# A change to a kernel

A Trainium2 kernel in Tile for eight cores. Each change is traced through the code before it is run; then its result is given, and at the end why.

## The inputs

From the reference program:

~~~python
kernel_name = 'mk_prb_d1_jaxref_r8_dfd5ea'
~~~

The reference program's inputs, by name, type and shape, before any split over the cores:

~~~text
L0_attn_hidden_states: bfloat16 [1, 2048, 128]
L0_attn_Wq: bfloat16 [128, 1024]
L0_attn_Wk: bfloat16 [128, 1024]
L0_attn_Wv: bfloat16 [128, 1024]
L0_attn_Wo: bfloat16 [1024, 128]
L0_attn_rel_emb: bfloat16 [32, 16]
L0_ffn_router_w: bfloat16 [128, 14]
L0_ffn_w1: bfloat16 [14, 128, 256]
L0_ffn_b1: bfloat16 [14, 256]
L0_ffn_w2: bfloat16 [14, 256, 128]
L0_ffn_b2: bfloat16 [14, 128]
~~~

## The kernel

This version passes the check below. Lines that stand in the diff are not repeated here, as marked.

~~~python
# ... lines 1 to 17 stand in the diff
def _bucket(rel):
    n = abs(rel)
    starts = [0, 1, 2, 3, 4, 5, 6, 7, 8, 12, 16, 23, 32, 46, 64, 91]
# ... lines 21 to 30 stand in the diff
    out_d = outs[0][0]
    Wq, Wk, Wv, Wo = (ins["L0_attn_W" + c] for c in "qkvo")
    rel = ins["L0_attn_rel_emb"]
# ... lines 34 to 39 stand in the diff
    from contextlib import ExitStack
    with ExitStack() as ctx:
        const = ctx.enter_context(tc.sbuf_pool(name="const", bufs=1))
# ... lines 43 to 151 stand in the diff
                kt = 2 * j + kk
                for h in range(2):
                    hp = slice(64 * h, 64 * h + 64)
                    nc.tensor.matmul(
                        s[:, h, kk * 256 : kk * 256 + 256],
                        lhsT=kT[hp, kt * 128 : kt * 128 + 128],
                        rhs=qT[hp, c * 256 : c * 256 + 256],
                        start=True, stop=True, skip_group_check=True,
# ... lines 160 to 166 stand in the diff
                    v = p[:, :, kk * 256 : kk * 256 + 256]
                    nc.vector.tensor_tensor(v, v, strip[:, :, 128 - 128 * kk : 384 - 128 * kk], ALU.mult)
            elif j == c - 1:
                v = p[:, :, 256:384]
                nc.vector.tensor_tensor(v, v, strip[:, :, 256:384], ALU.mult)
            elif j == c + 1:
# ... lines 173 to 179 stand in the diff
                    d = kt - (2 * c + qq)
                    vv = v1 if abs(d) <= 1 else (vL if d < 0 else vR)
# ... lines 182 to 196 stand in the diff
            nc.vector.tensor_tensor(oo[:], o[0][:], o1[:], ALU.add)
            z = oo[:, :, :, 64]
            rz = work.tile([128, 2, 2], F32, name="rz", tag="rz")
# ... lines 200 to 351 stand in the diff
~~~

## The check

Each version is built for the chip and then run in the instruction-level simulator with its race detector on. The run must end, and the outputs must be finite and agree with the reference within bounds. A version can fail by a data race, a semaphore race, a deadlock, NaN or inf, wrong values, a read of memory that it has not written, or a refusal by the build. The simulator fills memory that was never written with NaN and refuses most reads of bytes that still belong to an earlier tile. Tile gives a tile its slot at its first write; tiles of one tag take their slots in the order in which the code first writes them, while other ready work may be reordered; a deadlock over slots is found when the kernel is built.

## Change 1, to the kernel above

~~~diff
--- before.py
+++ after.py
@@ -1,17 +1,21 @@
 import numpy as np
+import ml_dtypes
 import concourse.bass as bass
 import concourse.tile as tile
 from concourse import mybir
 ACT = mybir.ActivationFunctionType
 ALU = mybir.AluOpType
 AX = mybir.AxisListType
+ET = mybir.EngineType
 F32 = mybir.dt.float32
 BF16 = mybir.dt.bfloat16
+I32 = mybir.dt.int32
 NT = 16
 NCH = 8
 NJ = 8
 NE = 14
 L = 512
+W = 258
 GROUPS = [list(range(8))]
 def input_shard_spec():
     return {}
@@ -21,10 +25,11 @@
     b = sum(1 for s in starts if n >= s) - 1
     return b + (16 if rel > 0 else 0)
 def _onehot():
-    oh = np.zeros((32, L), np.float32)
+    oh = np.zeros((32, L + 32), np.float32)
     for i in range(L):
         oh[_bucket(255 - i), i] = 1.0
-    return oh
+    oh[:, L:] = np.eye(32)
+    return oh.astype(ml_dtypes.bfloat16)
 def kernel(tc: tile.TileContext, ins: dict, outs: list) -> None:
     nc = tc.nc
     x_d = ins["L0_attn_hidden_states"][0]
@@ -34,6 +39,7 @@
     rw, w1, b1, w2, b2 = (ins["L0_ffn_" + n] for n in ("router_w", "w1", "b1", "w2", "b2"))
     oh_d = nc.inline_tensor(_onehot(), name="bucket_onehot")
     ident_d = nc.inline_tensor(np.eye(128, dtype=np.float32), name="ident_f32")
+    identb_d = nc.inline_tensor(np.eye(128).astype(ml_dtypes.bfloat16), name="ident_bf16")
     iota_d = nc.inline_tensor(np.tile(100.0 - np.arange(NE, dtype=np.float32), (128, 1)), name="iota_desc")
     skew_d = nc.dram_tensor("skew_scratch", [2, 128, L], BF16)
     oh_s = nc.dram_tensor("onehot_scratch", [NE, 256], BF16)
@@ -43,109 +49,130 @@
         work = ctx.enter_context(tc.sbuf_pool(name="work", bufs=3))
         ps_s = ctx.enter_context(tc.psum_pool(name="ps_s", bufs=2))
         ps_o = ctx.enter_context(tc.psum_pool(name="ps_o", bufs=1))
-        ps_m = ctx.enter_context(tc.psum_pool(name="ps_m", bufs=2))
-        pid_sp = nc.sync.partition_id()
-        pid_act = nc.scalar.partition_id()
+        ps_a = ctx.enter_context(tc.psum_pool(name="ps_a", bufs=1))
+        ps_b = ctx.enter_context(tc.psum_pool(name="ps_b", bufs=1))
+        ctx.enter_context(tc.manual_schedule(engines={ET.PE, ET.Activation, ET.SP}))
         x_sb = const.tile([128, NT, 128], BF16, name="x_sb")
         xv = x_d.rearrange("(t p) d -> p t d", p=128)
-        nc.sync.dma_start(out=x_sb[:, 0:4, :], in_=xv[:, 0:4, :])
         wq = const.tile([128, 128], BF16, name="wq")
         wk = const.tile([128, 128], BF16, name="wk")
         wv = const.tile([128, 128], BF16, name="wv")
         wo = const.tile([128, 128], BF16, name="wo")
-        rele = const.tile([32, 16], BF16, name="rele")
+        rel2 = const.tile([32, 2], BF16, name="rel2")
+        ident = const.tile([128, 128], BF16, name="ident")
         ident_f = const.tile([128, 128], F32, name="ident_f")
-        oh = const.tile([32, L], F32, name="oh")
+        oh = const.tile([32, L + 32], BF16, name="oh")
         iota = const.tile([128, NE], F32, name="iota")
         xo = const.tile([128, 2, 128], BF16, name="xo")
-        nc.gpsimd.dma_start(out=ident_f[:], in_=ident_d[:, :])
-        nc.gpsimd.dma_start(out=oh[:], in_=oh_d[:, :])
-        nc.scalar.dma_start(out=wk[:], in_=Wk[:, bass.ds(pid_act * 128, 128)])
-        nc.sync.dma_start(out=x_sb[:, 4:8, :], in_=xv[:, 4:8, :])
-        nc.scalar.dma_start(out=wq[:], in_=Wq[:, bass.ds(pid_act * 128, 128)])
-        nc.sync.dma_start(out=x_sb[:, 8:16, :], in_=xv[:, 8:16, :])
-        nc.scalar.dma_start(out=wv[:], in_=Wv[:, bass.ds(pid_act * 128, 128)])
-        rel2 = const.tile([32, 2], BF16, name="rel2")
-        nc.sync.dma_start(out=rel2[:], in_=rel[:, bass.ds(pid_sp * 2, 2)], allow_slow_non_contiguous=True)
-        nc.sync.dma_start(out=wo[:], in_=Wo[bass.ds(pid_sp * 128, 128), :])
-        nc.sync.dma_start(out=xo[:], in_=x_d[bass.ds(pid_sp * 256, 256), :].rearrange("(t p) d -> p t d", p=128))
         rw_sb = const.tile([128, NE], BF16, name="rw_sb")
         b1_sb = const.tile([NE, 256], BF16, name="b1_sb")
         b2_sb = const.tile([NE, 128], BF16, name="b2_sb")
         w1_sb = const.tile([128, NE, 256], BF16, name="w1_sb")
         w2_sb = const.tile([128, NE, 2, 128], BF16, name="w2_sb")
-        nc.sync.dma_start(out=rw_sb[:], in_=rw[:, :])
+        nc.sync.dma_start(out=x_sb[:, 0:2, :], in_=xv[:, 0:2, :])
+        nc.sync.dma_start(out=x_sb[:, 2:4, :], in_=xv[:, 2:4, :])
+        pid_act = nc.scalar.partition_id()
+        nc.scalar.dma_start(out=wk[:], in_=Wk[:, bass.ds(pid_act * 128, 128)])
+        nc.scalar.dma_start(out=wq[:], in_=Wq[:, bass.ds(pid_act * 128, 128)])
+        nc.gpsimd.dma_start(out=ident[:], in_=identb_d[:, :])
+        nc.gpsimd.dma_start(out=oh[:], in_=oh_d[:, :])
+        pid_sp = nc.sync.partition_id()
+        nc.sync.dma_start(out=rel2[:], in_=rel[:, bass.ds(pid_sp * 2, 2)], allow_slow_non_contiguous=True)
+        nc.sync.dma_start(out=x_sb[:, 4:8, :], in_=xv[:, 4:8, :])
+        nc.sync.dma_start(out=wv[:], in_=Wv[:, bass.ds(pid_sp * 128, 128)])
+        nc.sync.dma_start(out=x_sb[:, 8:12, :], in_=xv[:, 8:12, :])
+        nc.sync.dma_start(out=x_sb[:, 12:16, :], in_=xv[:, 12:16, :])
+        nc.gpsimd.dma_start(out=ident_f[:], in_=ident_d[:, :])
         nc.gpsimd.dma_start(out=iota[:], in_=iota_d[:, :])
-        nc.sync.dma_start(out=b1_sb[:], in_=b1[:, :])
-        nc.sync.dma_start(out=b2_sb[:], in_=b2[:, :])
-        nc.sync.dma_start(out=w1_sb[:], in_=w1.rearrange("e d f -> d e f"))
-        nc.sync.dma_start(out=w2_sb[:], in_=w2.rearrange("e (t p) d -> p e t d", p=128))
-        ident = const.tile([128, 128], BF16, name="ident")
-        nc.vector.tensor_copy(ident[:], ident_f[:])
-        oh_b = const.tile([32, L], BF16, name="oh_b")
-        nc.gpsimd.tensor_copy(oh_b[:], oh[:])
-        recv = [const.tile([128, 8, 260], BF16, name=f"recv{c}") for c in range(NCH)]
+        def late_loads():
+            nc.sync.dma_start(out=wo[:], in_=Wo[bass.ds(pid_sp * 128, 128), :])
+            nc.sync.dma_start(out=xo[:], in_=x_d[bass.ds(pid_sp * 256, 256), :].rearrange("(t p) d -> p t d", p=128))
+            nc.sync.dma_start(out=rw_sb[:], in_=rw[:, :])
+            nc.sync.dma_start(out=b1_sb[:], in_=b1[:, :])
+            nc.sync.dma_start(out=b2_sb[:], in_=b2[:, :])
+            nc.sync.dma_start(out=w1_sb[:], in_=w1.rearrange("e d f -> d e f"))
+            nc.sync.dma_start(out=w2_sb[:], in_=w2.rearrange("e (t p) d -> p e t d", p=128))
+        recv = [const.tile([128, 8, W], BF16, name=f"recv{c}") for c in range(NCH)]
         mrecv = const.tile([128, 8, 256], BF16, name="mrecv")
         cc = ctx.enter_context(
             tc.collective(replica_groups=GROUPS, shared_outs=[r[:] for r in recv] + [mrecv[:]], sems=NCH + 1)
         )
         def ln_stats(src, n, nm):
-            st = work.tile([128, n, 6], F32, name="st_" + nm, tag="st")
-            mv = work.tile([128, n, 2], F32, name="mv_" + nm, tag="mv")
+            st = const.tile([128, n, 6], F32, name="st_" + nm)
+            mv = const.tile([128, n, 2], F32, name="mv_" + nm)
             for t in range(n):
                 nc.vector.bn_stats(st[:, t, :], src[:, t, :])
+            for t in range(n):
                 nc.vector.bn_aggr(mv[:, t, :], st[:, t, :])
-            ve = work.tile([128, n], F32, name="ve_" + nm, tag="ve")
-            nc.vector.tensor_scalar(ve[:], mv[:, :, 1], 1e-5, None, ALU.add)
-            lnv = work.tile([128, n], F32, name="lnv_" + nm, tag="lnv")
-            nc.scalar.activation(lnv[:], ve[:], ACT.Ln)
-            rs = work.tile([128, n], F32, name="rs_" + nm, tag="rs")
-            nc.scalar.activation(rs[:], lnv[:], ACT.Exp, scale=-0.5)
-            return mv, rs
+            v = const.tile([128, n], F32, name="v_" + nm)
+            y = const.tile([128, n], F32, name="y_" + nm)
+            t1 = const.tile([128, n], F32, name="t_" + nm)
+            nc.vector.tensor_scalar(v[:], mv[:, :, 1], 1e-5, None, ALU.add)
+            nc.vector.tensor_scalar(y[:].bitcast(I32), v[:].bitcast(I32), -0.5, 1597463007.0, ALU.mult, ALU.add)
+            for _ in range(3):
+                nc.vector.scalar_tensor_tensor(t1[:], y[:], -0.5, y[:], ALU.mult, ALU.mult)
+                nc.vector.tensor_tensor(t1[:], t1[:], v[:], ALU.mult)
+                nc.vector.scalar_tensor_tensor(y[:], t1[:], 1.5, y[:], ALU.add, ALU.mult)
+            nb = const.tile([128, n], F32, name="nb_" + nm)
+            nc.vector.scalar_tensor_tensor(nb[:], mv[:, :, 0], -1.0, y[:], ALU.mult, ALU.mult)
+            return y, nb
         xnT = const.tile([128, NT, 128], BF16, name="xnT")
         qT = const.tile([128, 2048], BF16, name="qT")
         kT = const.tile([128, 2048], BF16, name="kT")
         v1 = const.tile([128, NT, 2, 65], BF16, name="v1")
         vL = const.tile([128, NT, 2, 65], BF16, name="vL")
         vR = const.tile([128, NT, 2, 65], BF16, name="vR")
-        nc.gpsimd.memset(v1[:], 1.0)
+        nc.gpsimd.memset(v1[:, :, :, 64:65], 1.0)
         strip = const.tile([128, 2, 384], BF16, name="strip")
         u_sb = const.tile([128, 2, L], BF16, name="u_sb")
         ends = const.tile([128, 2, 2], F32, name="ends")
-        def bias_setup():
-            nmax = work.tile([128, 2], F32, name="nmax")
+        nmax = const.tile([128, 2], F32, name="nmax")
+        def bias_mm(h):
+            ps = (ps_a if h == 0 else ps_b).tile([128, 512], F32, name="ps_u", tag="m")
+            nc.tensor.matmul(ps[:], lhsT=rel2[:, h : h + 1].to_broadcast([32, 128]), rhs=oh[:, 0:L], start=True, stop=True)
+            return ps
+        def bias_max():
+            pm = ps_o.tile([128, 2, 32], F32, name="pm", tag="o0")
             for h in range(2):
-                ps = ps_m.tile([128, 512], F32, name="ps_u", tag="m")
-                nc.tensor.matmul(ps[:], lhsT=rel2[:, h : h + 1].to_broadcast([32, 128]), rhs=oh_b[:], start=True, stop=True)
-                nc.vector.tensor_reduce(nmax[:, h : h + 1], ps[:], AX.X, ALU.max, negate=True)
-                nc.scalar.activation(u_sb[:, h, :], ps[:], ACT.Exp, bias=nmax[:, h : h + 1])
-                nc.vector.tensor_copy(ends[:, h, 0:1], u_sb[:, h, 510:511])
-                nc.vector.tensor_copy(ends[:, h, 1:2], u_sb[:, h, 0:1])
-                nc.sync.dma_start(out=skew_d[h, :, :], in_=u_sb[:, h, :])
-                flat = skew_d[h, :, :].flatten()
-                src = flat[127 : 127 + 128 * (L - 1)].rearrange("(p m) -> p m", p=128)[:, 0:384]
-                nc.sync.dma_start(out=strip[:, h, :], in_=src)
-        def group(g):
-            mv, rs = ln_stats(x_sb[:, 4 * g : 4 * g + 4, :], 4, f"g{g}")
-            pt = ps_m.tile([128, 4, 128], BF16, name="pt", tag="m")
-            for t in range(4):
-                xn = work.tile([128, 128], BF16, name="xn", tag="xn")
-                nc.vector.tensor_scalar(xn[:], x_sb[:, 4 * g + t, :], mv[:, t, 0:1], rs[:, t : t + 1], ALU.subtract, ALU.mult)
-                nc.tensor.transpose(pt[:, t, :], xn[:], ident[:])
-            nc.vector.tensor_copy(xnT[:, 4 * g : 4 * g + 4, :], pt[:])
-            rhs = xnT[:, 4 * g : 4 * g + 4, :]
-            for w, dst in ((wk, kT), (wq, qT)):
-                pp = ps_m.tile([128, 512], F32, name="pp", tag="m")
-                nc.tensor.matmul(pp[:], lhsT=w[:], rhs=rhs, start=True, stop=True)
-                nc.vector.tensor_copy(dst[:, g * 512 : (g + 1) * 512], pp[:])
-            pv = ps_m.tile([128, 4, 2, 64], F32, name="pv", tag="m")
-            for t in range(4):
-                nc.tensor.matmul(pv[:, t, :, :], lhsT=xnT[:, 4 * g + t, :], rhs=wv[:], start=True, stop=True, skip_group_check=True)
-            sl = slice(4 * g, 4 * g + 4)
+                nc.tensor.matmul(pm[:, h, :], lhsT=rel2[:, h : h + 1].to_broadcast([32, 128]), rhs=oh[:, L : L + 32], start=True, stop=True, skip_group_check=True)
+            nc.vector.tensor_reduce(nmax[:], pm[:], AX.X, ALU.max, negate=True)
+        def bias_exp(h, ps):
+            nc.scalar.activation(u_sb[:, h, :], ps[:], ACT.Exp, bias=nmax[:, h : h + 1])
+            nc.gpsimd.tensor_copy(ends[:, h, 0:1], u_sb[:, h, 510:511])
+            nc.gpsimd.tensor_copy(ends[:, h, 1:2], u_sb[:, h, 0:1])
+            nc.sync.dma_start(out=skew_d[h, :, :], in_=u_sb[:, h, :])
+        def bias_strip(h):
+            flat = skew_d[h, :, :].flatten()
+            src = flat[127 : 127 + 128 * (L - 1)].rearrange("(p m) -> p m", p=128)[:, 0:384]
+            nc.sync.dma_start(out=strip[:, h, :], in_=src)
+        def g_norm(t0, n, nm, eng):
+            y, nb = ln_stats(x_sb[:, t0 : t0 + n, :], n, nm)
+            xn = const.tile([128, n, 128], BF16, name="xn_" + nm)
+            for t in range(n):
+                e = eng[t % len(eng)]
+                e.tensor_scalar(xn[:, t, :], x_sb[:, t0 + t, :], y[:, t : t + 1], nb[:, t : t + 1], ALU.mult, ALU.add)
+            return xn
+        def g_trans(t0, n, xn, pool):
+            pt = pool.tile([128, n, 128], BF16, name="pt", tag="m")
+            for t in range(n):
+                nc.tensor.transpose(pt[:, t, :], xn[:, t, :], ident[:])
+            nc.vector.tensor_copy(xnT[:, t0 : t0 + n, :], pt[:])
+        def g_proj(t0, n, w, dst, pool, on_act=False):
+            pp = pool.tile([128, n * 128], F32, name="pp", tag="m")
+            nc.tensor.matmul(pp[:], lhsT=w[:], rhs=xnT[:, t0 : t0 + n, :], start=True, stop=True)
+            if on_act:
+                nc.scalar.copy(dst[:, t0 * 128 : (t0 + n) * 128], pp[:])
+            else:
+                nc.vector.tensor_copy(dst[:, t0 * 128 : (t0 + n) * 128], pp[:])
+        def g_v(t0, n, pool):
+            pv = pool.tile([128, n, 2, 64], F32, name="pv", tag="m")
+            for t in range(n):
+                nc.tensor.matmul(pv[:, t, :, :], lhsT=xnT[:, t0 + t, :], rhs=wv[:], start=True, stop=True, skip_group_check=True)
+            sl = slice(t0, t0 + n)
             nc.vector.tensor_copy(v1[:, sl, :, 0:64], pv[:])
             for h in range(2):
-                nc.gpsimd.tensor_scalar(vL[:, sl, h, :], v1[:, sl, h, :], ends[:, h, 0:1], None, ALU.mult)
-                nc.gpsimd.tensor_scalar(vR[:, sl, h, :], v1[:, sl, h, :], ends[:, h, 1:2], None, ALU.mult)
+                nc.gpsimd.tensor_scalar(vL[:, sl, h, :], v1[:, sl, h, :], ends[:, h, 0:1], 1.0, ALU.mult, ALU.mult)
+                nc.gpsimd.tensor_scalar(vR[:, sl, h, :], v1[:, sl, h, :], ends[:, h, 1:2], 1.0, ALU.mult, ALU.mult)
         def qk(c, j):
             s = ps_s.tile([128, 2, 512], F32, name="s", tag="s")
             for kk in range(2):
@@ -160,7 +187,7 @@
                     )
             return s
         def softexp(c, j, s):
-            p = work.tile([128, 2, 512], BF16, name="p", tag="p", bufs=4)
+            p = work.tile([128, 2, 512], BF16, name="p", tag="p", bufs=14)
             nc.scalar.activation(p[:], s[:], ACT.Exp)
             if j == c:
                 for kk in range(2):
@@ -173,7 +200,7 @@
                 v = p[:, :, 128:256]
                 nc.vector.tensor_tensor(v, v, strip[:, :, 0:128], ALU.mult)
             return p
-        def av(c, j, p, o):
+        def av(c, j, p, o, first, last):
             for kk in range(2):
                 kt = 2 * j + kk
                 for qq in range(2):
@@ -182,15 +209,16 @@
                     for h in range(2):
                         for half in range(2):
                             rp = slice(64 * half, 64 * half + 64)
-                            first = kt == 0 and qq == 0 and h == 0
-                            last = kt == NT - 1
                             nc.tensor.matmul(
                                 o[half][:, qq, h, :],
                                 lhsT=p[rp, h, kk * 256 + qq * 128 : kk * 256 + qq * 128 + 128],
                                 rhs=vv[rp, kt, h, :],
-                                start=first, stop=last, skip_group_check=True,
+                                start=first and kk == 0 and qq == 0 and h == 0,
+                                stop=last and kk == 1,
+                                skip_group_check=True,
                             )
-        def finish(c, o):
+        fin = {}
+        def finish1(c, o):
             o1 = work.tile([128, 2, 2, 65], F32, name="o1", tag="o1")
             nc.vector.tensor_copy(o1[:], o[1][:])
             oo = work.tile([128, 2, 2, 65], F32, name="oo", tag="oo")
@@ -200,152 +228,261 @@
             nc.vector.reciprocal(rz[:], z)
             on = work.tile([128, 2, 2, 64], BF16, name="on", tag="on")
             nc.vector.tensor_tensor(on[:], oo[:, :, :, 0:64], rz[:].unsqueeze(3).to_broadcast([128, 2, 2, 64]), ALU.mult)
-            pt = ps_m.tile([128, 2, 128], BF16, name="pto", tag="m")
+            fin[c] = on
+        def finish2(c):
+            on = fin[c]
+            pt = ps_a.tile([128, 2, 128], BF16, name="pto", tag="m")
             for qq in range(2):
                 nc.tensor.transpose(pt[:, qq, :], on[:, qq, :, :].rearrange("p h d -> p (h d)"), ident[:])
             oT = work.tile([128, 2, 128], BF16, name="oT", tag="oT")
             nc.vector.tensor_copy(oT[:], pt[:])
-            po = ps_m.tile([128, 2, 128], F32, name="po", tag="m")
+            fin[c] = oT
+        def finish3(c):
+            oT = fin[c]
+            po = ps_a.tile([128, 2, 128], F32, name="po", tag="m")
             for qq in range(2):
                 nc.tensor.matmul(po[:, qq, :], lhsT=oT[:, qq, :], rhs=wo[:], start=True, stop=True, skip_group_check=True)
-            snd = work.tile([128, 2, 130], BF16, name="snd", tag="snd")
-            nc.gpsimd.memset(snd[:, :, 128:130], 0.0)
+            snd = work.tile([128, 2, 129], BF16, name="snd", tag="snd")
+            nc.gpsimd.memset(snd[:, :, 128:129], 0.0)
             nc.vector.tensor_copy(snd[:, :, 0:128], po[:])
             inc = cc.remote_dma_broadcast_einops(
                 recv[c][:], snd[:].rearrange("p a b -> p (a b)"), remote_sem=cc.sems[c], repeat="R p f -> S p R f"
             )
             cc.wait_inc(cc.sems[c], inc, acquire=[recv[c][:]])
-        def combine(c):
+        sums = {}
+        def combine(c, eng):
             r = recv[c]
-            a = work.tile([128, 4, 260], BF16, name="ca", tag="ca")
-            nc.vector.tensor_tensor(a[:], r[:, 0:4, :], r[:, 4:8, :], ALU.add)
-            b = work.tile([128, 2, 260], BF16, name="cb", tag="cb")
-            nc.vector.tensor_tensor(b[:], a[:, 0:2, :], a[:, 2:4, :], ALU.add)
-            d = work.tile([128, 260], BF16, name="cd", tag="cd")
-            nc.vector.tensor_tensor(d[:], b[:, 0, :], b[:, 1, :], ALU.add)
-            base = work.tile([128, 256], BF16, name="cbase", tag="cbase")
-            nc.vector.tensor_tensor(
-                base[:].rearrange("p (a b) -> p a b", a=2), x_sb[:, 2 * c : 2 * c + 2, :],
-                mrecv[:, c, :].rearrange("p (a b) -> p a b", a=2), ALU.add)
+            a = work.tile([128, 4, W], BF16, name="ca", tag="ca")
+            eng.tensor_tensor(a[:], r[:, 0:4, :], r[:, 4:8, :], ALU.add)
+            b = work.tile([128, 2, W], BF16, name="cb", tag="cb")
+            eng.tensor_tensor(b[:], a[:, 0:2, :], a[:, 2:4, :], ALU.add)
+            d = work.tile([128, 2, 129], BF16, name="cd", tag=f"cd{c}", bufs=1)
+            eng.tensor_tensor(d[:].rearrange("p a b -> p (a b)"), b[:, 0, :], b[:, 1, :], ALU.add)
+            sums[c] = d
+        base = const.tile([128, NT, 128], BF16, name="base")
+        def mk_base():
+            nc.gpsimd.tensor_tensor(base[:], x_sb[:], mrecv[:].rearrange("p c (a b) -> p (c a) b", a=2), ALU.add)
+        def emit_out(c, eng):
             f = work.tile([128, 2, 128], BF16, name="cf", tag="cf")
-            nc.vector.tensor_tensor(f[:], base[:].rearrange("p (a b) -> p a b", a=2), d[:].rearrange("p (a b) -> p a b", a=2)[:, :, 0:128], ALU.add)
+            eng.tensor_tensor(f[:], base[:, 2 * c : 2 * c + 2, :], sums[c][:, :, 0:128], ALU.add)
             nc.sync.dma_start(out=out_d[c * 256 : c * 256 + 256, :].rearrange("(t p) d -> p t d", p=128), in_=f[:])
         moe = {}
-        def moe_route():
-            mv, rs = ln_stats(xo, 2, "own")
-            xnf = work.tile([128, 2, 128], F32, name="xnf")
-            for t in range(2):
-                nc.vector.tensor_scalar(xnf[:, t, :], xo[:, t, :], mv[:, t, 0:1], rs[:, t : t + 1], ALU.subtract, ALU.mult)
-            pt = ps_m.tile([128, 2, 128], F32, name="pt_own", tag="m")
-            for t in range(2):
-                nc.tensor.transpose(pt[:, t, :], xnf[:, t, :], ident_f[:])
-            xTf = work.tile([128, 2, 128], F32, name="xTf")
+        def moe_ln():
+            y, nb = ln_stats(xo, 2, "own")
+            xnf = const.tile([128, 2, 128], F32, name="xnf")
+            for t in range(2):
+                nc.vector.tensor_scalar(xnf[:, t, :], xo[:, t, :], y[:, t : t + 1], nb[:, t : t + 1], ALU.mult, ALU.add)
+            rwf = const.tile([128, NE], F32, name="rwf")
+            nc.gpsimd.tensor_copy(rwf[:], rw_sb[:])
+            moe.update(xnf=xnf, rwf=rwf)
+        def moe_tr():
+            pt = ps_b.tile([128, 2, 128], F32, name="pt_own", tag="m")
+            for t in range(2):
+                nc.tensor.transpose(pt[:, t, :], moe["xnf"][:, t, :], ident_f[:])
+            xTf = const.tile([128, 2, 128], F32, name="xTf")
             nc.vector.tensor_copy(xTf[:], pt[:])
             xTb = const.tile([128, 256], BF16, name="xTb")
             nc.gpsimd.tensor_copy(xTb[:], xTf[:].rearrange("p a b -> p (a b)"))
-            rwf = work.tile([128, NE], F32, name="rwf")
-            nc.gpsimd.tensor_copy(rwf[:], rw_sb[:])
-            pl = ps_m.tile([128, 2, NE], F32, name="pl", tag="m")
-            for t in range(2):
-                nc.tensor.matmul(pl[:, t, :], lhsT=xTf[:, t, :], rhs=rwf[:], start=True, stop=True, skip_group_check=True)
-            lg = work.tile([128, 2, NE], F32, name="lg")
+            moe.update(xTf=xTf, xTb=xTb)
+        def moe_logits():
+            pl = ps_b.tile([128, 2, NE], F32, name="pl", tag="m")
+            for t in range(2):
+                nc.tensor.matmul(pl[:, t, :], lhsT=moe["xTf"][:, t, :], rhs=moe["rwf"][:], start=True, stop=True, skip_group_check=True)
+            lg = const.tile([128, 2, NE], F32, name="lg")
             nc.vector.tensor_copy(lg[:], pl[:])
-            nm = work.tile([128, 2], F32, name="nm")
+            nm = const.tile([128, 2], F32, name="nm")
             nc.vector.tensor_reduce(nm[:], lg[:], AX.X, ALU.max, negate=True)
-            sm = work.tile([128, 2], F32, name="sm")
-            ex = work.tile([128, 2, NE], F32, name="ex")
-            tt = work.tile([128, 2, NE], F32, name="tt")
+            ex = const.tile([128, 2, NE], F32, name="ex")
+            tt = const.tile([128, 2, NE], F32, name="tt")
             for t in range(2):
                 nc.vector.tensor_scalar(lg[:, t, :], lg[:, t, :], nm[:, t : t + 1], None, ALU.add)
                 nc.vector.scalar_tensor_tensor(tt[:, t, :], lg[:, t, :], 0.0, iota[:], ALU.is_ge, ALU.mult)
-            nc.scalar.activation(ex[:], lg[:], ACT.Exp)
-            nc.vector.tensor_reduce(sm[:], ex[:], AX.X, ALU.add)
+            m2 = const.tile([128, 2], F32, name="m2")
+            nc.vector.tensor_reduce(m2[:], tt[:], AX.X, ALU.max)
+            ohm = const.tile([128, 2, NE], BF16, name="ohm")
+            for t in range(2):
+                nc.vector.tensor_scalar(ohm[:, t, :], tt[:, t, :], m2[:, t : t + 1], None, ALU.is_equal)
+            moe.update(lg=lg, ex=ex, ohm=ohm)
+        def moe_weight():
+            nc.scalar.activation(moe["ex"][:], moe["lg"][:], ACT.Exp)
+            sm = const.tile([128, 2], F32, name="sm")
+            nc.vector.tensor_reduce(sm[:], moe["ex"][:], AX.X, ALU.add)
             wt = const.tile([128, 2], F32, name="wt")
             nc.vector.reciprocal(wt[:], sm[:])
-            m2 = work.tile([128, 2], F32, name="m2")
-            nc.vector.tensor_reduce(m2[:], tt[:], AX.X, ALU.max)
-            ohm = work.tile([128, 2, NE], BF16, name="ohm")
-            for t in range(2):
-                nc.vector.tensor_scalar(ohm[:, t, :], tt[:, t, :], m2[:, t : t + 1], None, ALU.is_equal)
-            ptm = ps_m.tile([NE, 2, 128], BF16, name="ptm", tag="m")
-            for t in range(2):
-                nc.tensor.transpose(ptm[:, t, :], ohm[:, t, :], ident[:])
+            moe["wt"] = wt
+        def moe_mask():
+            ptm = ps_b.tile([NE, 2, 128], BF16, name="ptm", tag="m")
+            for t in range(2):
+                nc.tensor.transpose(ptm[:, t, :], moe["ohm"][:, t, :], ident[:])
             ohT = const.tile([NE, 256], BF16, name="ohT")
             nc.vector.tensor_copy(ohT[:], ptm[:].rearrange("e a b -> e (a b)"))
             nc.sync.dma_start(out=oh_s[:, :], in_=ohT[:])
             msk = const.tile([128, NE, 256], BF16, name="msk")
             nc.sync.dma_start(out=msk[:], in_=oh_s[:, :].unsqueeze(0).to_broadcast([128, NE, 256]))
-            moe.update(xTb=xTb, wt=wt, ohT=ohT, msk=msk)
-        def moe_mask_x(lo, hi):
-            if "xm" not in moe:
-                moe["xm"] = const.tile([128, NE, 256], BF16, name="xm")
-            nc.gpsimd.tensor_tensor(
-                moe["xm"][:, lo:hi, :], moe["msk"][:, lo:hi, :],
+            moe.update(ohT=ohT, msk=msk)
+        xm = const.tile([128, NE, 256], BF16, name="xm")
+        hm = const.tile([128, 2, NE, 256], BF16, name="hm")
+        hid = const.tile([128, 2, 256], BF16, name="hid")
+        def moe_mask_x(lo, hi, eng):
+            eng.tensor_tensor(
+                xm[:, lo:hi, :], moe["msk"][:, lo:hi, :],
                 moe["xTb"][:].unsqueeze(1).to_broadcast([128, hi - lo, 256]), ALU.mult)
-        def moe_w1():
-            hid = const.tile([128, 2, 256], BF16, name="hid")
-            ph = ps_m.tile([128, 2, 256], F32, name="ph", tag="m")
+        def moe_mask_h(ft, lo, hi, eng):
+            eng.tensor_tensor(
+                hm[:, ft, lo:hi, :], moe["msk"][:, lo:hi, :],
+                hid[:, ft, :].unsqueeze(1).to_broadcast([128, hi - lo, 256]), ALU.mult)
+        def w1_jobs():
+            jobs = []
+            def alloc():
+                moe["ph"] = ps_b.tile([128, 2, 256], F32, name="ph", tag="m")
+            def bias(ft):
+                nc.tensor.matmul(moe["ph"][:, ft, :], lhsT=b1_sb[:, 128 * ft : 128 * ft + 128], rhs=moe["ohT"][:], start=ft == 0, stop=False, skip_group_check=True)
+            def mm(ft, e):
+                nc.tensor.matmul(moe["ph"][:, ft, :], lhsT=w1_sb[:, e, 128 * ft : 128 * ft + 128], rhs=xm[:, e, :], start=False, stop=e == NE - 1, skip_group_check=True)
+            jobs.append(lambda: (alloc(), bias(0), bias(1)))
+            for e in range(NE):
+                jobs.append(lambda e=e: (mm(0, e), mm(1, e)))
+            return jobs
+        def moe_gelu():
+            nc.scalar.activation(hid[:], moe["ph"][:], ACT.Gelu)
+        def w2_jobs():
+            jobs = []
+            def alloc():
+                moe["pmo"] = ps_b.tile([128, 2, 128], F32, name="pmo", tag="m")
+            def bias(t):
+                nc.tensor.matmul(moe["pmo"][:, t, :], lhsT=moe["ohT"][:, 128 * t : 128 * t + 128], rhs=b2_sb[:], start=t == 0, stop=False, skip_group_check=True)
+            def mm(t, ft, e):
+                nc.tensor.matmul(moe["pmo"][:, t, :], lhsT=hm[:, ft, e, 128 * t : 128 * t + 128], rhs=w2_sb[:, e, ft, :], start=False, stop=(ft == 1 and e == NE - 1), skip_group_check=True)
+            jobs.append(lambda: (alloc(), bias(0), bias(1)))
             for ft in range(2):
-                fs = slice(128 * ft, 128 * ft + 128)
-                nc.tensor.matmul(ph[:, ft, :], lhsT=b1_sb[:, fs], rhs=moe["ohT"][:], start=True, stop=False, skip_group_check=True)
                 for e in range(NE):
-                    nc.tensor.matmul(ph[:, ft, :], lhsT=w1_sb[:, e, fs], rhs=moe["xm"][:, e, :], start=False, stop=e == NE - 1, skip_group_check=True)
-            nc.scalar.activation(hid[:], ph[:], ACT.Gelu)
-            moe["hid"] = hid
-        def moe_mask_h(ft, lo, hi):
-            if "hm" not in moe:
-                moe["hm"] = const.tile([128, 2, NE, 256], BF16, name="hm")
-            nc.gpsimd.tensor_tensor(
-                moe["hm"][:, ft, lo:hi, :], moe["msk"][:, lo:hi, :],
-                moe["hid"][:, ft, :].unsqueeze(1).to_broadcast([128, hi - lo, 256]), ALU.mult)
-        def moe_w2():
-            po = ps_m.tile([128, 2, 128], F32, name="pmo", tag="m")
-            for t in range(2):
-                ts_ = slice(128 * t, 128 * t + 128)
-                nc.tensor.matmul(po[:, t, :], lhsT=moe["ohT"][:, ts_], rhs=b2_sb[:], start=True, stop=False, skip_group_check=True)
-                for ft in range(2):
-                    for e in range(NE):
-                        nc.tensor.matmul(po[:, t, :], lhsT=moe["hm"][:, ft, e, ts_], rhs=w2_sb[:, e, ft, :], start=False, stop=(ft == 1 and e == NE - 1), skip_group_check=True)
-            mo = work.tile([128, 2, 128], BF16, name="mo")
-            for t in range(2):
-                nc.vector.tensor_scalar(mo[:, t, :], po[:, t, :], moe["wt"][:, t : t + 1], None, ALU.mult)
+                    jobs.append(lambda e=e, ft=ft: (mm(0, ft, e), mm(1, ft, e)))
+            return jobs
+        def moe_send():
+            mo = const.tile([128, 2, 128], BF16, name="mo")
+            for t in range(2):
+                nc.vector.tensor_scalar(mo[:, t, :], moe["pmo"][:, t, :], moe["wt"][:, t : t + 1], None, ALU.mult)
             inc = cc.remote_dma_broadcast_einops(
                 mrecv[:], mo[:].rearrange("p a b -> p (a b)"), remote_sem=cc.sems[NCH], repeat="R p f -> S p R f")
             cc.wait_inc(cc.sems[NCH], inc, acquire=[mrecv[:]])
-        bias_setup()
-        steps = [(c, j) for c in range(NCH) for j in range(NJ)]
-        prev = None
+        steps = []
+        for jp in range(4):
+            for c in range(2):
+                steps += [(c, 2 * jp), (c, 2 * jp + 1)]
+        for c in range(2, NCH):
+            order = [j for j in (c, c - 1, c + 1) if j < NJ]
+            order += [j for j in range(NJ) if j not in order]
+            steps += [(c, j) for j in order]
+        avq = []
+        for c in range(NCH):
+            avq += [(c, j) for (cc_, j) in steps if cc_ == c]
+        step_of = {s: i for i, s in enumerate(steps)}
+        bias_max()
+        psu = [bias_mm(0), bias_mm(1)]
+        xn0 = g_norm(0, 2, "g0", [nc.vector])
+        bias_exp(0, psu[0])
+        bias_exp(1, psu[1])
+        bias_strip(0)
+        bias_strip(1)
+        g_trans(0, 2, xn0, ps_a)
+        xn1 = g_norm(2, 2, "g1", [nc.vector, nc.gpsimd])
+        g_proj(0, 2, wk, kT, ps_b)
+        g_proj(0, 2, wq, qT, ps_a, on_act=True)
+        events = {}
+        def at(i, f):
+            events.setdefault(i, []).append(f)
+        xns = {}
+        def norm_group(g):
+            xns[g] = g_norm(4 * g, 4, f"G{g}", [nc.gpsimd])
+        def pe_group_a(g):
+            g_trans(4 * g, 4, xns[g], ps_a)
+        def pe_group_b(g):
+            g_proj(4 * g, 4, wk, kT, ps_b)
+        def head2():
+            g_trans(2, 2, xn1, ps_a)
+            g_proj(2, 2, wk, kT, ps_b)
+            g_proj(2, 2, wq, qT, ps_a)
+            norm_group(1)
+            g_v(0, 4, ps_b)
+            late_loads()
+        at(0, head2)
+        at(2, lambda: (pe_group_a(1), pe_group_b(1), norm_group(2)))
+        at(4, lambda: g_v(4, 4, ps_a))
+        at(6, lambda: (pe_group_a(2), pe_group_b(2), norm_group(3)))
+        at(8, lambda: g_v(8, 4, ps_a))
+        at(10, lambda: (pe_group_a(3), pe_group_b(3)))
+        at(11, lambda: (g_v(12, 4, ps_a), moe_ln()))
+        at(12, lambda: g_proj(4, 4, wq, qT, ps_b))
+        at(13, lambda: (g_proj(8, 4, wq, qT, ps_a)))
+        at(14, lambda: (g_proj(12, 4, wq, qT, ps_b)))
+        at(15, moe_tr)
+        at(17, moe_logits)
+        at(19, moe_weight)
+        at(20, moe_mask)
+        for k in range(7):
+            at(22 + k, lambda k=k: moe_mask_x(2 * k, 2 * k + 2, nc.vector))
+        w1j = w1_jobs()
+        for k, f in enumerate(w1j):
+            at(25 + (k * 2) // 3, f)
+        tg = 25 + (len(w1j) * 2) // 3 + 1
+        at(tg, moe_gelu)
+        for k in range(14):
+            ft, e0 = k // 7, 2 * (k % 7)
+            at(tg + 1 + k // 2, lambda ft=ft, e0=e0: moe_mask_h(ft, e0, e0 + 2, nc.vector))
+        w2j = w2_jobs()
+        for k, f in enumerate(w2j):
+            at(tg + 3 + k // 3, f)
+        tm = tg + 3 + len(w2j) // 3 + 1
+        at(tm, moe_send)
+        at(tm + 6, mk_base)
+        for c in range(6):
+            at(min(62, max(tm + 7 + c, 8 * c + 20)), lambda c=c: emit_out(c, nc.gpsimd))
         o = None
-        for i, (c, j) in enumerate(steps):
-            if c == 0 and j % 2 == 0:
-                group(j // 2)
-            s = qk(c, j)
-            p = softexp(c, j, s)
-            if prev is not None:
-                pc, pj, pp = prev
-                if pj == 0:
+        ptr = 0
+        slot = 0
+        ps = {}
+        LAG = 2
+        nsteps = len(steps)
+        done_c = {}
+        while ptr < len(avq):
+            i = slot
+            if i < nsteps:
+                c, j = steps[i]
+                s = qk(c, j)
+                ps[(c, j)] = softexp(c, j, s)
+            for f in events.pop(i, []):
+                f()
+            njobs = 0
+            while ptr < len(avq) and njobs < (2 if i < nsteps else 1):
+                c, j = avq[ptr]
+                si = step_of[(c, j)]
+                lag = LAG if i < nsteps - 1 else 1
+                if si > i - lag:
+                    break
+                first = ptr % NJ == 0
+                last = ptr % NJ == NJ - 1
+                if first:
+                    if njobs > 0:
+                        break
                     o = [ps_o.tile([128, 2, 2, 65], F32, name=f"o{h}", tag=f"o{h}") for h in range(2)]
-                av(pc, pj, pp, o)
-                if pj == NJ - 1:
-                    finish(pc, o)
-            if (c, j) == (1, 2):
-                moe_route()
-            if (c, j) == (1, 5):
-                moe_mask_x(0, 7)
-                moe_mask_x(7, NE)
-            if (c, j) == (3, 0):
-                moe_w1()
-                for ft in range(2):
-                    moe_mask_h(ft, 0, 7)
-                    moe_mask_h(ft, 7, NE)
-            if (c, j) == (5, 4):
-                moe_w2()
-            if j == 6 and c >= 2 and c >= 7:
-                for cx in range(6):
-                    combine(cx)
-            prev = (c, j, p)
-        pc, pj, pp = prev
-        av(pc, pj, pp, o)
-        finish(pc, o)
-        combine(6)
-        combine(7)
+                av(c, j, ps[(c, j)], o, first, last)
+                ptr += 1
+                njobs += 1
+                if last:
+                    finish1(c, o)
+                    if c < NCH - 1:
+                        at(i + 2, lambda c=c: finish2(c))
+                        at(i + 3, lambda c=c: finish3(c))
+                        if c < 6:
+                            at(i + 8, lambda c=c: combine(c, nc.gpsimd))
+                    break
+            slot += 1
+        for i in sorted(events):
+            for f in events[i]:
+                f()
+        finish2(7)
+        finish3(7)
+        combine(6, nc.vector)
+        emit_out(6, nc.vector)
+        combine(7, nc.vector)
+        emit_out(7, nc.vector)
~~~

### Trace

1. Inventory, in diff order.
   - Header: `ET`, `I32`, `W = 258`. `_onehot` becomes bf16 [32, 544] with an identity in columns 512..543. `identb_d` is a new bf16 identity.
   - Pools: `ps_m` is replaced by `ps_a` and `ps_b` (bufs=1). `manual_schedule` covers PE, Activation and SP. Loads are reordered; `late_loads` is deferred. `recv` is [128, 8, 258].
   - `ln_stats`: the Ln/Exp pair becomes an integer guess plus three Newton rounds on VectorE, in const tiles.
   - Bias code is split, `pm` borrows tag `o0`, and `group` is split into `g_norm`, `g_trans`, `g_proj`, `g_v`.
   - `p` gets bufs=14; `av` takes `first` and `last`; `finish` is split in three; `snd` is [128, 2, 129].
   - `combine`, `mk_base`, `emit_out` and the MoE code become closures; an event table drives 65 slots.

2. PSUM space. `s` is [128, 2, 512] F32, 4 KiB or two banks, times 2 buffers: 4 banks. `o0` and `o1` take 2, `ps_a` 1, `ps_b` 1. The total is exactly 8. `pm` (256 bytes) shares `o0` with the 1040-byte accumulator. `pp` at n=4 is 2048 bytes, one bank; `ph` is also 2048.

3. SBUF space. Large const tiles: x_sb 4096, w1 and w2 14336, recv 33024, mrecv 4096, xnT/qT/kT 12288, the three v tiles 12480, msk and xm 14336, hm 14336, base 4096, the xn tiles 4096. With the rest this is near 132 KB. Work adds 28672 for `p` and roughly 25 KB more. About 187 KB stays well under 208 KiB.

4. Does the Newton code give rsqrt? `v` bits times -0.5 plus 1597463007 is the standard guess. The Trainium skill says VectorE computes in FP32 and converts integer operands, so the guess is rounded by about 64 to 128 units in 2^23, roughly 1e-5. Then `t1 = -0.5*y*y`, `t1*v`, `(t1 + 1.5)*y` is the right iteration, and three rounds repair the guess. `nb = -mean*y`, so `x*y + nb` equals the former subtract-then-multiply form.

5. Bias maximum. `oh[:, L : L + 32]` is the identity, so `pm[:, h, :]` holds the 32 embedding values and `nmax` their negated maximum. It may include a bucket never used, but this scales every weight of a head alike, and column 64 carries the same factor into `reciprocal(rz[:], z)`. The second `start=True` into the bank clears bits only, and the first product is already finished.

6. Are kT and qT written before `qk` reads them? Slots 0..3 are (0,0), (0,1), (1,0), (1,1). `head2` at slot 0 writes tiles 2 and 3 of kT and qT ahead of slots 1 and 2. Group 1 keys are at slot 2 for (0,2) at slot 4; group 2 at 6 for slot 8; group 3 at 10 for slot 12. qT for c=2 arrives at slot 12, used at 16. `xns` groups are made at slots 0, 2, 6 and consumed at 2, 6, 10.

7. Are the values ready? `av(0,0)` runs at slot 2, after `g_v(0,4)` at 0. `av(0,2)` is at slot 6 (`g_v` at 4), `av(0,4)` at 10 (`g_v` at 8), `av(0,6)` at 14 (`g_v` at 11). `memset(v1[:, :, :, 64:65], 1.0)` plus the copy into 0:64 covers all 65 columns that `vL` and `vR` read.

8. Can `p` deadlock? At slot 15, 16 tiles have been made and seven consumed. Even with strict rotation, p16 reuses (1,0), consumed by `av` at slot 16. That `av` sits behind `qk` of slot 16 on PE, which needs only `s` from slot 14 to be read. ACT therefore waits for PE and PE does not wait for that softexp. Slots 16..19 drain c=1 two at a time.

9. End of the loop. c=2 finishes at slot 25, then c=3 at 33, c=6 at 57. At slot 63 the lag is 1 and two jobs run; slot 64 consumes step 63 and calls `finish1(7)`. `finish2(6)` and `finish3(6)` are at 59 and 60. Nothing is dropped.

10. Accumulation flags. For each c, `first` and kk, qq, h all zero sets `start` once per `o[half]` bank. The skill's PSUM page says this clears the whole bank's bits, so later columns overwrite and then add. The two row halves write different banks, as required. `ph` and `pmo` set start only for the first bias, and the second bias meets clear bits: sound too.

11. MoE timing. msk is at slot 20; xm slices at 22..28; w1 jobs at 25..34 (job 13, expert 12, at 33 against its mask at 28). tg = 36. hm slices are at 37..43; w2 jobs at 39..48. Expert 0 of ft 1 is masked at 40 and used at 44. tm = 49 sends. `ph` holds `ps_b` during 25..36 and no other `ps_b` tile is requested there; the finish tiles use `ps_a`.

12. Outputs. `mk_base` is at 55; `emit_out` 0..5 at 56..61; `combine(5)` at 57, ahead of 61. `sums[c]` has its own tag per c. The 258-wide rows match `snd` (2 × 129), with column 128 zeroed and 0:128 copied, so no unwritten byte is sent.

13. Could in-order SP or ACT close a cycle? SP issues the skew writes, strip reads, late loads, the `oh_s` pair, then outputs; each waits only for earlier program text. The skew store and strip read go through DRAM, where queue order gives no completion order; as the dependency tracker works on accesses and both use `skew_d[h]`, the read waits on the store. ACT's gelu needs w1 products issued by slot 34. Across cores, `combine(c)` waits for sends already issued by the same program on each peer.

14. Operands. GpSimd computes only on SBUF tiles (`x_sb`, `recv`, `base`, `u_sb` among them), while every PSUM evacuation is on VectorE or ACT. `late_loads` at slot 0 precedes `moe_ln`, the w1 jobs and `finish3`. Which engine carries the remote sends and waits is not visible.

15. Weighing: no certain fault emerged. The riskiest new access is the reuse of `p` slots under in-order ACT and PE, closed by `av(c, j, ps[(c, j)], o, first, last)` not depending on the current softexp. Remaining risk lies in the builder's treatment of `manual_schedule` with one-buffer PSUM pools and of the integer bitcast. The forecast is a pass.

Verdict before the run: it passes the check (chance of passing: 75 in 100).

### Result

The version passed the check.

## Why change 1 passed

A near version read memory that it had not written, or went out of bounds:

~~~text
concourse.bass_interp.WorkerFailure: Worker process crashed during simulation: 1 (exit code 1), 2 (exit code 1), 3 (exit code 1), 4 (exit code 1), 5 (exit code 1), 6 (exit code 1), 7 (exit code 1), 8 (exit code 1)
Worker 1 raised RuntimeError: Attempt to read data for sbuf tensor strip_166 (id: 37) accessed memory that's uninitialized
(The other workers' errors are in this exception's `raised`, and on stderr.)
~~~

From that version to this one:

~~~diff
--- before.py
+++ after.py
@@ -383,4 +383,6 @@
         bias_exp(0, psu[0])
         bias_exp(1, psu[1])
+        bias_strip(0)
+        bias_strip(1)
         g_trans(0, 2, xn0, ps_a)
         xn1 = g_norm(2, 2, "g1", [nc.vector, nc.gpsimd])
@@ -401,6 +403,4 @@
             g_proj(2, 2, wk, kT, ps_b)
             g_proj(2, 2, wq, qT, ps_a)
-            bias_strip(0)
-            bias_strip(1)
             norm_group(1)
             g_v(0, 4, ps_b)
~~~

Program order decides this: a read is tied only to writes the code has already issued. `softexp` multiplies `p` by `strip` for near-diagonal pairs. The first slot takes `(0, 0)`, so `j == c` and `nc.vector.tensor_tensor(v, v, strip[:, :, 128 - 128 * kk : 384 - 128 * kk], ALU.mult)` is traced at once. In each slot, `ps[(c, j)] = softexp(c, j, s)` comes before `for f in events.pop(i, []):`. A producer placed in `head2`, registered by `at(0, head2)`, is therefore already too late for slot 0.

Here `bias_strip(0)` and `bias_strip(1)` stand directly after `bias_exp(1, psu[1])`, before the loop. The `nc.sync.dma_start(out=strip[:, h, :], in_=src)` for each head precedes every reader, and it follows the `skew_d` store that it reads.

The near version moved those two calls into `head2`. `softexp(0, 0, s)` then read `strip` with no earlier write, and the message names `strip_166` as uninitialized. It does not name the reading instruction; by code order that is likely slot 0's multiply. The order comes from the code, the refusal from the message.

On a chip. No chip run of this version is shown, and a pass in the simulator leaves that open.

The trace in hindsight. Steps 6 and 7 test the loop's order for `kT`, `qT` and the value tiles, and their slot numbers recount correctly, but neither asks who writes `strip` before slot 0. Step 13 treats only the `skew_d` store and strip read as a pair, and step 15 names `p` slot reuse as the riskiest access. The pass is thus forecast without closing the access that broke the near version. The result settles for this build the doubts left in step 15: `manual_schedule`, the one-buffer PSUM pools and the integer bitcast. Step 13 relied on how the dependency tracker treats `skew_d`; the run raised no race there.

To carry over. When setup work is moved into callbacks of a software-pipelined loop, check where in the slot the callbacks run, and confirm each tile's write is traced before the first slot's own compute reads it.
